# A change to a kernel

A Trainium2 kernel in raw Bass. Each change is traced through the code before it is run; then its result is given, and at the end why.

## The inputs

From the reference program:

~~~python
kernel_name = 'mk_hybrid_d1_jaxref_r8_ef65d2'
~~~

The reference program's inputs, by name, type and shape:

~~~text
L0_attn_a_x: float32 [4, 512, 128]
L0_attn_a_w_qkv: float32 [128, 384]
L0_attn_a_b_qkv: float32 [384]
L0_attn_a_w_proj: float32 [128, 128]
L0_attn_a_b_proj: float32 [128]
L0_attn_b_Wq: float32 [128, 128]
L0_attn_b_bq: float32 [128]
L0_attn_b_Wd: float32 [128, 32]
L0_attn_b_bd: float32 [32]
L0_attn_b_Wu: float32 [32, 256]
L0_attn_b_bu: float32 [256]
L0_attn_b_Wo: float32 [128, 128]
L0_attn_b_bo: float32 [128]
L0_ffn_wqkv: float32 [2, 128, 1536]
L0_ffn_q_scale: float32 [2, 64]
L0_ffn_k_scale: float32 [2, 64]
L0_ffn_wo: float32 [2, 512, 128]
L0_ffn_ln_g: float32 [2, 128]
L0_ffn_ln_b: float32 [2, 128]
L0_ffn_w1: float32 [2, 128, 682]
L0_ffn_b1: float32 [2, 682]
L0_ffn_w2: float32 [2, 341, 128]
L0_ffn_b2: float32 [2, 128]
~~~

## The kernel

This version passes the check below. Parts that the changes do not touch are left out, as marked.

~~~python
from contextlib import ExitStack
import numpy as np
import concourse.bass as bass
from concourse import mybir
F32 = mybir.dt.float32
F32R = mybir.dt.float32r
BF16 = mybir.dt.bfloat16
ACT = mybir.ActivationFunctionType
ALU = mybir.AluOpType
AX_X = mybir.AxisListType.X
P = 128
T = 512
NB = 2
BANKS = 8
HA, DA = 16, 8
# ... lines 16 to 18 left out
HW, DW, WIN = 8, 64, 64
PAIRS = HW // 2
SPAN = P + WIN
HID = 341
# ... lines 23 to 26 left out
_WIDTHS = [("ident", P), ("mean", P), ("cosq", T), ("sinq", T), ("cosk", T), ("sink", T),
# ... lines 28 to 38 left out
def constants():
# ... lines 40 to 45 left out
    col("mean")[:] = 1.0 / P
# ... lines 47 to 51 left out
    scale = base[None, :] ** ((t - T // 2) / np.float32(WIN // 2))[:, None]
    freqs, scale = (np.concatenate([a, a], -1).T for a in (freqs, scale))
    cos, sin = np.cos(freqs), np.sin(freqs)
    sin = sin * np.where(np.arange(DW) < DW // 2, -1, 1)[:, None]
    for name, table in (("cosq", cos * scale), ("sinq", sin * scale), ("cosk", cos / scale), ("sink", sin / scale)):
# ... lines 57 to 98 left out
def build(nc, a, out):
    x_d = a["L0_attn_a_x"]
    B = x_d.shape[0]
    with ExitStack() as top:
        def sb(name, shape, dt=F32, ctx=top):
            return ctx.enter_context(nc.sbuf_tensor(name, shape, dt))
        psum = top.enter_context(nc.psum_tensor("psum", [P, BANKS, T], F32))
        const = sb("const", [P, CONST_COLS])
        constb = sb("constb", [P, CONSTB_COLS], BF16)
        spread_w = sb("spread_w", [P, SPREAD_COLS], F32R)
        X = sb("X", [P, NB, T])
        Y = sb("Y", [P, NB, T])
        H = sb("H", [P, NB, T])
        eps = sb("eps", [P, 1])
        wa = sb("wa", [P, 3 * P])
        wpa = sb("wpa", [P, P])
        bqk = sb("bqk", [P, 3])
        bpa = sb("bpa", [P, 1])
        wq_b = sb("wq_b", [P, P])
        bq_b = sb("bq_b", [P, 1])
        wd_b = sb("wd_b", [P, 32])
        bd_b = sb("bd_b", [32, 1])
        wu_b = sb("wu_b", [33, 2 * P])
        wo_b = sb("wo_b", [P, P])
        bo_b = sb("bo_b", [P, 1])
        wqkv = sb("wqkv", [P, 3 * T])
        wo = sb("wo", [P, PAIRS, P])
        w1 = sb("w1", [P, 2 * HID])
        w2 = sb("w2", [P, 3, P])
        b1 = sb("b1", [P, 6])
        vecs = sb("vecs", [P, 3])
        qks = sb("qks", [P, 4])
        def cst(name, lo=0, n=None):
            s, e = CONST[name]
            return const[:, s + lo:e if n is None else s + lo + n]
        def cstb(name, lo=0, n=None):
            s, e = CONSTB[name]
            return constb[:, s + lo:e if n is None else s + lo + n]
        ident, mean_w = cst("ident"), cst("mean")
        def load_layer(sp, layer, sem):
            def row(name):
# ... lines 140 to 145 stand in the diff
                *((b1[0:w, 3 * part + i:3 * part + i + 1],
                   row("L0_ffn_b1")[:, HID * part + lo:HID * part + lo + w].rearrange("a (p c) -> (a p) c", c=1))
                  for part in range(2) for i, (lo, w) in enumerate(HID_BLOCKS)),
                (vecs[:, 0:1], row("L0_ffn_ln_g").rearrange("a (p c) -> (a p) c", c=1)),
                (vecs[:, 1:2], row("L0_ffn_ln_b").rearrange("a (p c) -> (a p) c", c=1)),
                (vecs[:, 2:3], row("L0_ffn_b2").rearrange("a (p c) -> (a p) c", c=1)),
            ):
                sp.dma_start(dst, src).then_inc(sem, 16)
                n += 16
            return n
        def load_layer_attention(sp, layer, sem):
# ... lines 157 to 164 stand in the diff
                    pieces.append((qks[DW * h:DW * h + DW, at:at + 1], v))
                    for s in range(2):
                        dst = DW * h + 32 * s
                        pieces.append((qks[dst:dst + 32, at + 2:at + 3], v[32 * (1 - s):32 * (1 - s) + 32, :]))
            for dst, src in pieces:
                sp.dma_start(dst, src).then_inc(sem, 16)
                n += 16
            return n
        parts_d = nc.dram_tensor("parts", [NB, 2, 3, P, T], BF16).ap()
        minus_ones = nc.dram_tensor("minus_ones", [1, HA, T], BF16).ap()
        s = Phase(nc, "load")
        casting = ExitStack()
        constb_f = casting.enter_context(nc.sbuf_tensor("constb_f", [P, CONSTB_COLS + SPREAD_COLS], F32))
        minus = casting.enter_context(nc.sbuf_tensor("minus", [HA, T], BF16))
        block = nc.Block()
        with block:
            @block.vector
            def _(dve):
                nc.vector.memset(minus[:, :], -1.0).then_inc(s("minus"), 1)
                dve.wait_ge(s("tables"), 16)
                nc.vector.tensor_copy(constb[:, :], constb_f[:, 0:CONSTB_COLS]).then_inc(s("tables_cast"), 1)
                nc.vector.tensor_copy(spread_w[:, :], constb_f[:, CONSTB_COLS:]).then_inc(s("tables_cast"), 1)
            @block.sync
            def _(sp):
                n = 0
                sp.dma_start(constb_f[:, :], a["constb"]).then_inc(s("tables"), 16)
                sp.wait_ge(s("minus"), 1)
                sp.dma_start(minus_ones[0], minus[:, :]).then_inc(s("loaded"), 16)
                n += 16
                wu = a["L0_attn_b_Wu"].rearrange("r (h c d) -> c r h d", c=2, d=DA)
                bu = a["L0_attn_b_bu"].rearrange("(o h c d) -> c o h d", o=1, c=2, d=DA)
                def column(v):
                    return v.rearrange("(p c) -> p c", c=1)
                for dst, src in (
                    (const[:, :], a["const"]),
                    (wa[:, :], a["L0_attn_a_w_qkv"]), (wpa[:, :], a["L0_attn_a_w_proj"]),
                    *((bqk[:, i:i + 1], column(a["L0_attn_a_b_qkv"][P * i:P * i + P])) for i in range(3)),
                    (bpa[:, :], column(a["L0_attn_a_b_proj"])),
                    (wq_b[:, :], a["L0_attn_b_Wq"]), (bq_b[:, :], column(a["L0_attn_b_bq"])),
                    (wd_b[:, :], a["L0_attn_b_Wd"]), (bd_b[:, :], column(a["L0_attn_b_bd"])),
                    (wu_b[0:32, 0:P].rearrange("r (h d) -> r h d", d=DA), wu[0]),
                    (wu_b[0:32, P:2 * P].rearrange("r (h d) -> r h d", d=DA), wu[1]),
                    (wu_b[32:33, 0:P].rearrange("r (h d) -> r h d", d=DA), bu[0]),
                    (wu_b[32:33, P:2 * P].rearrange("r (h d) -> r h d", d=DA), bu[1]),
                    (wo_b[:, :], a["L0_attn_b_Wo"]), (bo_b[:, :], column(a["L0_attn_b_bo"])),
# ... lines 210 to 216 stand in the diff
            def _(pool):
                nc.gpsimd.memset(eps[:, :], LN_EPS).then_inc(s("eps"), 1)
                pool.wait_ge(s("eps"), 1)
        s.close()
        casting.close()
        g = Kept()
        g.psum, g.X, g.Y, g.H, g.eps, g.cst = psum, X, Y, H, eps, cst
        g.cstb, g.ident, g.mean_w, g.x_d, g.wa, g.wpa = cstb, ident, mean_w, x_d, wa, wpa
        g.bqk, g.bpa, g.wq_b, g.bq_b, g.wd_b, g.bd_b = bqk, bpa, wq_b, bq_b, wd_b, bd_b
# ... lines 226 to 231 stand in the diff
                feed_forward(nc, g, layer, 0)
            attention_b(nc, g)
            with nc.Fori(0, 2) as layer:
                feed_forward(nc, g, layer, 1)
            store(nc, g, out, pair)
def shift_dve(nc, s, g, n):
    nc.vector.tensor_copy(g.H[0:64, n, :], g.Y[0:64, n, :])
    nc.vector.tensor_copy(g.H[64:P, n, 1:T], g.Y[64:P, n, 0:T - 1])
    nc.vector.memset(g.H[64:P, n, 0:1], 0.0).then_inc(s("shifted"), 1)
def attention_a(nc, a, g, pair):
    psum, X, Y, eps, cst, ident, mean_w = g.psum, g.X, g.Y, g.eps, g.cst, g.ident, g.mean_w
    wa, wpa, bqk, bpa, x_d, parts_d = g.wa, g.wpa, g.bqk, g.bpa, g.x_d, g.parts_d
    with ExitStack() as ctx:
        def sb(name, shape, dt=F32):
            return ctx.enter_context(nc.sbuf_tensor(name, shape, dt))
        QS = sb("QS", [P, NB, HA, T], BF16)
        KS = sb("KS", [P, NB, HA, T], BF16)
        VA = sb("VA", [P, NB, 4, HA, 16])
        OC = sb("OC", [P, NB, 4, T])
        with ExitStack() as prep:
            def sp_(name, shape, dt=F32):
                return prep.enter_context(nc.sbuf_tensor(name, shape, dt))
            XT = sp_("XT", [P, NB, 4, P])
            XC = sp_("XC", [P, NB, T])
            SQ = sp_("SQ", [P, NB, T])
            SD = sp_("SD", [P, NB, T])
            RS = sp_("RS", [P, NB, T])
            QF = sp_("QF", [P, NB, 2, T])
            PRT = sp_("PRT", [P, NB, 2, 3, T], BF16)
            R1 = sp_("R1", [P, NB, 2, T])
            s = Phase(nc, "a1")
            block = nc.Block()
            with block:
                @block.sync
                def _(sp):
                    for n in range(NB):
                        src = x_d[bass.ds(pair * NB + n, 1)].rearrange("a (t p) d -> p (a t) d", p=P)
                        sp.dma_start(XT[:, n, :, :], src).then_inc(s(f"x_loaded{n}"), 16)
                    for n in range(NB):
                        for w in range(2):
                            sp.wait_ge(s("split"), 2 * n + w + 1)
                            sp.dma_start(parts_d[n, w].rearrange("c (p) t -> p c t", p=P),
                                         PRT[:, n, w, :, :]).then_inc(s(f"parts_out{n}{w}"), 16)
                    sp.wait_ge(s("stacks_zero"), NB * 3)
                    for n in range(NB):
                        for w, dst in ((0, QS), (1, KS)):
                            sp.wait_ge(s(f"parts_out{n}{w}"), 16)
                            for i in range(3):
                                for j in range(3):
                                    part, slot = (i, 3 * i + j) if w == 0 else (j, 3 * i + j)
                                    src = parts_d[n, w, part].rearrange("(h d) t -> d h t", d=DA)
                                    sp.dma_start(dst[DA * slot:DA * slot + DA, n, :, :], src)\
                                      .then_inc(s("stacked"), 16)
                    for n in range(NB):
                        sp.dma_start(KS[GUARD_ROW:GUARD_ROW + 1, n, :, :],
                                     g.minus_ones).then_inc(s("stacked"), 16)
                    sp.wait_ge(s("stacked"), 16 * (NB * 2 * SLOTS + NB))
# ... lines 289 to 369 left out
        with ExitStack() as main:
# ... lines 371 to 382 left out
            with block:
                @block.tensor
                def _(pe):
                    def scores(unit, j):
# ... lines 387 to 429 left out
                    for u in range(LAG):
                        for j in range(2):
                            scores(u, j)
                    turn_maxima(0)
                    for u in range(UNITS):
                        ahead = u + LAG < UNITS
                        if ahead:
                            scores(u + LAG, 0)
# ... lines 438 to 440 left out
                        if ahead:
                            scores(u + LAG, 1)
# ... lines 443 to 470 left out
                def _(sp):
                    for u in range(UNITS):
                        n, h = where(u)
                        sp.wait_ge(s("row_made"), u + 1)
                        for j in range(2):
                            sp.dma_start(QS[GUARD_ROW:GUARD_ROW + 1, n, h + j, :], MROW[j:j + 1, u % 4, :])\
                              .then_inc(s(f"row_in{u % 4}"), 16)
                @block.scalar
                def _(act):
# ... lines 480 to 483 left out
                    for u in range(UNITS):
                        for j in range(2):
# ... lines 486 to 488 left out
                            for half in range(2):
                                i = head * 2 + half
                                act.wait_ge(s("scored_by_key"), i + 1)
                                nc.scalar.activation(PT[:, head % 8, 2 * half:2 * half + 2, :],
                                                     psum[:, SLOT[i % 2][0]:SLOT[i % 2][1] + 1, :], ACT.Exp,
                                                     scale=float(DA) ** -0.5).then_inc(s("exped"), 1)
# ... lines 495 to 498 left out
        with ExitStack() as tail:
# ... lines 500 to 506 left out
            with block:
# ... lines 508 to 527 left out
                def _(dve):
# ... lines 529 to 541 left out
                                                       scalar=bpa[:, 0:1], in1=X[:, n, :],
                                                       op0=ALU.add, op1=ALU.add).then_inc(s("x_new"), 1)
                    norm_dve(nc, dve, s, g, bufs)
                    for n in range(NB):
                        dve.wait_ge(s("y_new"), n + 1)
                        shift_dve(nc, s, g, n)
            s.close()
def ln_buffers(alloc):
    return {k: alloc("ln_" + k, [P, NB, T]) for k in ("centered", "squared", "sd", "recip")}
def norm_pe(nc, pe, s, g, b):
    psum, X, mean_w = g.psum, g.X, g.mean_w
    for n in range(NB):
        pe.wait_ge(s("x_new"), n + 1)
        nc.tensor.matmul(psum[:, 4 * n, :], mean_w, X[:, n, :], start=True, stop=True).then_inc(s("ln_mean"), 1)
    for n in range(NB):
        pe.wait_ge(s("ln_squared"), n + 1)
        nc.tensor.matmul(psum[:, 4 * n + 3, :], mean_w, b["squared"][:, n, :], start=True, stop=True)\
          .then_inc(s("ln_var"), 1)
def norm_act(nc, act, s, g, b):
    psum, eps = g.psum, g.eps
    for n in range(NB):
        act.wait_ge(s("ln_centered"), n + 1)
        nc.scalar.activation(b["squared"][:, n, :], b["centered"][:, n, :], ACT.Square).then_inc(s("ln_squared"), 1)
    for n in range(NB):
        act.wait_ge(s("ln_var"), n + 1)
        nc.scalar.activation(b["sd"][:, n, :], psum[:, 4 * n + 3, :], ACT.Sqrt, bias=eps[:, 0:1])\
          .then_inc(s("ln_sd"), 1)
def norm_dve(nc, dve, s, g, b):
    psum, X, Y = g.psum, g.X, g.Y
    for n in range(NB):
        dve.wait_ge(s("ln_mean"), n + 1)
        nc.vector.tensor_tensor(b["centered"][:, n, :], X[:, n, :], psum[:, 4 * n, :], ALU.subtract)\
          .then_inc(s("ln_centered"), 1)
    for n in range(NB):
        dve.wait_ge(s("ln_sd"), n + 1)
        nc.vector.reciprocal(b["recip"][:, n, :], b["sd"][:, n, :]).then_inc(s("ln_recip"), 1)
        dve.wait_ge(s("ln_recip"), n + 1)
# ... lines 579 to 601 stand in the diff
    wqkv, wo, w1, w2, b1, vecs, qks = g.wqkv, g.wo, g.w1, g.w2, g.b1, g.vecs, g.qks
    BLOCKS = 2 * PAIRS
    SQUARES = 6
    plan = feed_forward_schedule()
    order = []
    for stage, *i in plan:
        if stage == "project":
            order += [("main", *i), ("rot", *i)]
        elif stage == "ssq" and i[1] == 0:
            order += [("ssq", i[0])]
        elif stage in ("value", "wo", "mean", "var", "w2"):
            order += [(stage, *i)]
        elif stage == "spread":
            order += [("spread", i[0], 2 * i[1] + w) for w in range(2)]
        elif stage in ("scores", "by_key"):
            order += [(stage, *i, j, half) for j in range(2) for half in range(2)]
        elif stage == "sums":
            order += [("den", *i), ("num", *i)]
        elif stage == "w1":
            order += [("gate", *i), ("up", *i)]
    at = {use: i for i, use in enumerate(order)}
    def bank(*use):
        return at[use] % BANKS
    def last_read(use):
        kind, *i = use
        if kind in ("main", "rot"):
            return "rotated", BLOCKS * i[0] + i[1] + 1
        if kind == "value":
            return "v_copied", 4 * i[0] + i[1] + 1
        if kind == "spread":
            return "qk_ready", BLOCKS * i[0] + i[1] + 1
        if kind in ("scores", "by_key"):
            return "maxed" if kind == "scores" else "exped", 4 * i[0] + 2 * i[1] + i[2] + 1
        if kind in ("gate", "up"):
            return "hidden", 3 * i[0] + i[1] + 1
        return {"ssq": "sd", "den": "den_refined", "num": "o_ready", "wo": "y_mid", "mean": "ln_centered",
                "var": "ln_sd", "w2": "y_new"}[kind], i[0] + 1
    with ExitStack() as ctx:
        def sb(name, shape, dt=F32):
            return ctx.enter_context(nc.sbuf_tensor(f"f{call}_{name}", shape, dt))
        WR = sb("WR", [P, 2 * T])
        QZ = sb("QZ", [P, NB, HW, T])
        QB = sb("QB", [P, NB, HW, T], BF16)
        K = sb("K", [P, NB, PAIRS, T])
        KB = sb("KB", [P, NB, PAIRS, WIN + T], BF16)
        V = sb("V", [P, NB, 4, T])
        O = sb("O", [P, NB, PAIRS, T])
        SQ = sb("SQ", [P, SQUARES, T])
        R = sb("R", [P, T])
        RH = sb("RH", [P, T], F32R)
        RL = sb("RL", [P, T], F32R)
        MIX = sb("MIX", [P, 2, 2, T])
        PT = sb("PT", [P, 4, 4 * SPAN])
        M = sb("M", [P, 4, 4])
        D = sb("D", [P, 4, 4, P], BF16)
        RD = sb("RD", [P, 2, T])
        def centered(n):
            return K[:, n, 0, :]
        def ln_squared(n):
            return K[:, n, 1, :]
        def ln_sd(n):
            return K[:, n, 2, :]
        def hidden(n, part, blk):
            return QZ[:, n, 3 * part + blk, :]
        s = Phase(nc, f"f{call}")
        block = nc.Block()
# ... lines 668 to 680 stand in the diff
                for n in range(NB):
                    for j in range(2):
                        other = slice(DW * (1 - j), DW * (1 - j) + DW)
                        nc.gpsimd.memset(QZ[other, n, j:HW:2, :], 0.0).then_inc(s("zeroed"), 1)
                        pool.wait_ge(s("zeroed"), 3 * n + j + 1)
                    nc.gpsimd.memset(KB[:, n, :, 0:WIN], 0.0).then_inc(s("zeroed"), 1)
                    pool.wait_ge(s("zeroed"), 3 * n + 3)
                for stage, *i in plan:
                    if stage == "project":
                        n, b = i
                        pool.wait_ge(s("rotated"), BLOCKS * n + b + 1)
                        dst = K[:, n, b // 2, :] if b % 2 else O[:, n, b // 2, :]
                        nc.gpsimd.tensor_tensor(dst, MIX[:, b % 2, 0, :], MIX[:, b % 2, 1, :], ALU.add)\
                          .then_inc(s("rotation_added"), 1)
                    elif stage == "scores":
                        for j in range(2):
                            head = 2 * i[0] + j
                            pool.wait_ge(s("maxed"), 2 * head + 2)
                            if head >= 4:
                                pool.wait_ge(s("by_key"), 2 * (head - 4) + 2)
                            nc.gpsimd.tensor_tensor(
                                D[:, head % 4, :, :],
                                cstb("ident")[:, None, :].to_broadcast([P, 4, P]),
                                M[:, head % 4, :, None].to_broadcast([P, 4, P]), ALU.mult).then_inc(s("diag"), 1)
            @block.tensor
            def _(pe):
                def take(*use):
                    i = at[use]
                    if i >= BANKS:
                        name, value = last_read(order[i - BANKS])
                        pe.wait_ge(s(name), value)
                    return psum[:, i % BANKS, :]
                def project(n, b):
                    col = P * (PAIRS * (b % 2) + b // 2)
                    nc.tensor.matmul(take("main", n, b), wqkv[:, col:col + P], H[:, n, :],
                                     start=True, stop=True).then_inc(s("main"), 1)
# ... lines 717 to 720 left out
                def ssq(n, part):
                    if part == 0:
                        take("ssq", n)
                        blocks = range(0, SQUARES)
                    else:
                        blocks = range(SQUARES, BLOCKS)
                    dst = psum[:, bank("ssq", n), :]
                    pe.wait_ge(s("squared"), BLOCKS * n + blocks[-1] + 1)
# ... lines 729 to 734 left out
                    last.then_inc(s("ssq"), 1)
                def value(n, t):
                    nc.tensor.matmul(take("value", n, t), H[:, n, P * t:P * t + P], wqkv[:, 2 * T:3 * T],
                                     start=True, stop=True).then_inc(s("value"), 1)
                def spread(n, c):
                    pe.wait_ge(s("norm_split"), n + 1)
                    for w in range(2):
                        dst = take("spread", n, 2 * c + w)
                        rows = g.spread_w[:, P * (2 * c + w):P * (2 * c + w) + P]
                        nc.tensor.matmul(dst, rows, RH[:, :], start=True, stop=False)
                        nc.tensor.matmul(dst, rows, RL[:, :], start=False, stop=True).then_inc(s("spread"), 1)
                def scores(i):
                    n, c = i // PAIRS, i % PAIRS
                    pe.wait_ge(s("cast"), BLOCKS * n + 2 * c + 2)
                    for j in range(2):
                        for half in range(2):
                            dst = take("scores", i, j, half)
# ... lines 752 to 758 left out
                            last.then_inc(s("scores"), 1)
                def by_key(i):
                    n, c = i // PAIRS, i % PAIRS
                    for j in range(2):
                        head = 2 * i + j
                        pe.wait_ge(s("diag"), head + 1)
                        for half in range(2):
                            dst = take("by_key", i, j, half)
# ... lines 767 to 771 left out
                                                 QZ[:, n, 2 * c + j, P * tile:P * tile + width],
                                                 start=True, stop=False)
                                nc.tensor.matmul(part, cstb("ident"), cstb("mask_k", 0, width),
                                                 start=False, stop=False)
                                diag = D[:, head % 4, :, :].rearrange("p a b -> p (a b)")
                                last = nc.tensor.matmul(part, cstb("minus1"), diag[:, P * tile:P * tile + width],
                                                        start=False, stop=True)
                            last.then_inc(s("by_key"), 1)
                def sums(i):
                    n, c = i // PAIRS, i % PAIRS
                    pe.wait_ge(s("exped"), 4 * i + 4)
                    for kind in ("den", "num"):
                        dst = take(kind, i)
                        for tile in range(4):
                            width = min(SPAN, T - P * tile)
                            for j in range(2):
                                weights = (V[:, n, tile, DW * (2 * c + j):DW * (2 * c + j) + DW] if kind == "num"
                                           else cst("ones"))
                                last = nc.tensor.matmul(
                                    dst[DW * j:DW * j + DW, P * tile:P * tile + width], weights,
                                    PT[:, (2 * i + j) % 4, SPAN * tile:SPAN * tile + width],
                                    start=(tile == 0), stop=(tile == 3), skip_group_check=True)
                        last.then_inc(s(kind), 1)
                for stage, *i in plan:
                    if stage == "project":
                        project(*i)
                    elif stage == "ssq":
                        ssq(*i)
                    elif stage == "value":
                        value(*i)
                    elif stage == "spread":
                        spread(*i)
                    elif stage == "scores":
                        scores(*i)
                    elif stage == "by_key":
                        by_key(*i)
                    elif stage == "sums":
# ... lines 809 to 814 stand in the diff
                            last = nc.tensor.matmul(dst, wo[:, c, :], O[:, n, c, :], start=(c == 0),
                                                    stop=(c == PAIRS - 1))
# ... lines 817 to 823 stand in the diff
                        n = i[0]
                        pe.wait_ge(s("ln_squared"), n + 1)
                        nc.tensor.matmul(take("var", n), g.mean_w, ln_squared(n), start=True, stop=True)\
                          .then_inc(s("var"), 1)
                    elif stage == "w1":
                        n, blk = i
                        lo, w = HID_BLOCKS[blk]
                        pe.wait_ge(s("ln_done"), n + 1)
                        for kind, first in (("gate", HID), ("up", 0)):
                            nc.tensor.matmul(take(kind, n, blk)[0:w, :], w1[:, first + lo:first + lo + w],
                                             H[:, n, :], start=True, stop=True).then_inc(s(kind), 1)
                    elif stage == "w2":
                        n = i[0]
                        dst = take("w2", n)
                        for blk, (lo, w) in enumerate(HID_BLOCKS):
                            pe.wait_ge(s("hidden"), 3 * n + blk + 1)
                            last = nc.tensor.matmul(dst, w2[0:w, blk, :], hidden(n, 1, blk)[0:w, :],
                                                    start=(blk == 0), stop=(blk == 2))
                        last.then_inc(s("w2"), 1)
            @block.scalar
            def _(act):
                for stage, *i in plan:
                    if stage == "project":
                        n, b = i
                        act.wait_ge(s("main"), BLOCKS * n + b + 1)
                        if n or b >= SQUARES:
                            act.wait_ge(s("ssq"), 2 * n + 1 if b >= SQUARES else 2 * n)
                        nc.scalar.activation(SQ[:, b % SQUARES, :], psum[:, bank("main", n, b), :], ACT.Square)\
                          .then_inc(s("squared"), 1)
                    elif stage == "ssq" and i[1] == 1:
                        n = i[0]
                        act.wait_ge(s("ssq"), 2 * n + 2)
                        if n:
                            act.wait_ge(s("norm_split"), n)
                        nc.scalar.activation(R[:, :], psum[:, bank("ssq", n), :], ACT.Sqrt).then_inc(s("sd"), 1)
                        nc.scalar.preload_act_table_set(EXP_AND_LN)
                    elif stage == "value":
                        n, t = i
                        act.wait_ge(s("value"), 4 * n + t + 1)
                        nc.scalar.activation(V[:, n, t, :], psum[:, bank("value", n, t), :], ACT.Copy)\
                          .then_inc(s("v_copied"), 1)
                    elif stage == "by_key":
                        i = i[0]
                        for j in range(2):
                            if i >= 2:
                                act.wait_ge(s("num"), i - 1)
                            for half in range(2):
                                act.wait_ge(s("by_key"), 4 * i + 2 * j + half + 1)
                                width = SPAN + min(SPAN, T - P * (2 * half + 1))
                                nc.scalar.activation(
                                    PT[:, (2 * i + j) % 4, 2 * SPAN * half:2 * SPAN * half + width],
                                    psum[:, bank("by_key", i, j, half), 0:width], ACT.Exp, scale=8.0)\
                                  .then_inc(s("exped"), 1)
                    elif stage == "sums":
                        i = i[0]
                        act.wait_ge(s("den"), i + 1)
                        if i >= 2:
                            act.wait_ge(s("o_ready"), i - 1)
                        nc.scalar.activation(RD[:, i % 2, :], psum[:, bank("den", i), :], ACT.Ln)\
                          .then_inc(s("den_log"), 1)
                        act.wait_ge(s("den_log"), i + 1)
                        nc.scalar.activation(RD[:, i % 2, :], RD[:, i % 2, :], ACT.Exp, scale=-1.0)\
                          .then_inc(s("den_recip"), 1)
                    elif stage == "mean":
                        n = i[0]
                        act.wait_ge(s("ln_centered"), n + 1)
                        nc.scalar.activation(ln_squared(n), centered(n), ACT.Square).then_inc(s("ln_squared"), 1)
                    elif stage == "var":
                        n = i[0]
                        act.wait_ge(s("var"), n + 1)
                        nc.scalar.activation(ln_sd(n), psum[:, bank("var", n), :], ACT.Sqrt,
                                             bias=eps[:, 0:1]).then_inc(s("ln_sd"), 1)
                        if n == 0:
                            nc.scalar.preload_act_table_set(EXP_AND_LN)
# ... lines 898 to 903 stand in the diff
            @block.vector
            def _(dve):
                heads = wqkv[:, 0:2 * T].rearrange("p (h s d) -> p h s d", s=2, d=DW // 2)
                swapped = WR[:, :].rearrange("p (h s d) -> p h s d", s=2, d=DW // 2)
                for part in range(2):
                    last = nc.vector.tensor_copy(swapped[:, :, part, :], heads[:, :, 1 - part, :])
                last.then_inc(s("swapped"), 1)
                def rotate(n, b):
                    i, w = BLOCKS * n + b, b % 2
                    if i >= 2:
                        dve.wait_ge(s("rotation_added"), i - 1)
                    dve.wait_ge(s("squared"), i + 1)
                    nc.vector.scalar_tensor_tensor(
                        out=MIX[:, b % 2, 0, :], in0=psum[:, bank("main", n, b), :], scalar=qks[:, w:w + 1],
                        in1=cst("cosk" if w else "cosq"), op0=ALU.mult, op1=ALU.mult)
                    dve.wait_ge(s("rot"), i + 1)
                    nc.vector.scalar_tensor_tensor(
                        out=MIX[:, b % 2, 1, :], in0=psum[:, bank("rot", n, b), :], scalar=qks[:, w + 2:w + 3],
                        in1=cst("sink" if w else "sinq"), op0=ALU.mult, op1=ALU.mult).then_inc(s("rotated"), 1)
                def norm(n):
                    dve.wait_ge(s("sd"), n + 1)
                    nc.vector.tensor_scalar(R[:, :], R[:, :], 1e-12, None, ALU.max).then_inc(s("clipped"), 1)
                    dve.wait_ge(s("clipped"), n + 1)
                    nc.vector.reciprocal(R[:, :], R[:, :]).then_inc(s("norm_recip"), 1)
                    dve.wait_ge(s("norm_recip"), n + 1)
                    if n:
                        dve.wait_ge(s("spread"), BLOCKS * n)
                    nc.vector.tensor_copy(RH[:, :], R[:, :]).then_inc(s("norm_high"), 1)
                    dve.wait_ge(s("norm_high"), n + 1)
                    nc.vector.tensor_tensor(RL[:, :], R[:, :], RH[:, :].bitcast(F32), ALU.subtract)\
                      .then_inc(s("norm_split"), 1)
                def normalise(n, c):
                    for w in range(2):
                        i = BLOCKS * n + 2 * c + w
                        dve.wait_ge(s("spread"), i + 1)
                        dve.wait_ge(s("rotation_added"), i + 1)
                        if i == 0:
                            dve.wait_ge(s("zeroed"), 3 * NB)
                        r = psum[:, bank("spread", n, 2 * c + w), :]
# ... lines 943 to 954 left out
                def maxima(i):
                    for j in range(2):
# ... lines 957 to 959 left out
                        for half in range(2):
                            dve.wait_ge(s("scores"), 2 * head + half + 1)
                            nc.vector.tensor_reduce(
                                M[:, head % 4, 2 * half:2 * half + 2],
                                psum[:, bank("scores", i, j, half), 0:2 * SPAN].rearrange("p (k x) -> p k x", k=2),
                                AX_X, ALU.max).then_inc(s("maxed"), 1)
                def divide(i):
                    n, c = i // PAIRS, i % PAIRS
                    dve.wait_ge(s("den_recip"), i + 1)
                    nc.vector.tensor_tensor(O[:, n, c, :], psum[:, bank("den", i), :], RD[:, i % 2, :],
                                            ALU.mult).then_inc(s("den_refined"), 1)
                    dve.wait_ge(s("den_refined"), i + 1)
                    nc.vector.scalar_tensor_tensor(out=RD[:, i % 2, :], in0=O[:, n, c, :], scalar=-2.0,
                                                   in1=RD[:, i % 2, :], op0=ALU.add, op1=ALU.mult)\
                      .then_inc(s("minus_recip"), 1)
                    dve.wait_ge(s("minus_recip"), i + 1)
                    dve.wait_ge(s("num"), i + 1)
                    nc.vector.tensor_tensor(O[:, n, c, :], psum[:, bank("num", i), :], RD[:, i % 2, :],
                                            ALU.mult).then_inc(s("o_ready"), 1)
                for stage, *i in plan:
                    if stage == "project":
                        rotate(*i)
                    elif stage == "norm":
                        norm(*i)
                    elif stage == "spread":
                        normalise(*i)
                    elif stage == "scores":
                        maxima(*i)
                    elif stage == "divide":
                        divide(*i)
                    elif stage == "wo":
                        n = i[0]
                        dve.wait_ge(s("wo"), n + 1)
                        nc.vector.tensor_tensor(Y[:, n, :], Y[:, n, :], psum[:, bank("wo", n), :], ALU.subtract)\
                          .then_inc(s("y_mid"), 1)
                        dve.wait_ge(s("y_mid"), n + 1)
                        shift_dve(nc, s, g, n)
                    elif stage == "mean":
                        n = i[0]
                        dve.wait_ge(s("mean"), n + 1)
                        nc.vector.tensor_tensor(centered(n), H[:, n, :], psum[:, bank("mean", n), :], ALU.subtract)\
# ... lines 1001 to 1006 stand in the diff
                        nc.vector.scalar_tensor_tensor(out=H[:, n, :], in0=centered(n), scalar=vecs[:, 0:1],
                                                       in1=ln_sd(n), op0=ALU.mult, op1=ALU.mult)\
                          .then_inc(s("ln_scaled"), 1)
                        dve.wait_ge(s("ln_scaled"), n + 1)
                        nc.vector.tensor_scalar(H[:, n, :], H[:, n, :], vecs[:, 1:2], None, ALU.add)\
                          .then_inc(s("ln_done"), 1)
                    elif stage == "w1":
                        n, blk = i
                        w = HID_BLOCKS[blk][1]
                        dve.wait_ge(s("up"), 3 * n + blk + 1)
                        dve.wait_ge(s("gated"), 3 * n + blk + 1)
                        nc.vector.scalar_tensor_tensor(
                            out=hidden(n, 1, blk)[0:w, :], in0=psum[0:w, bank("up", n, blk), :],
                            scalar=b1[0:w, blk:blk + 1], in1=hidden(n, 0, blk)[0:w, :],
                            op0=ALU.add, op1=ALU.mult).then_inc(s("hidden"), 1)
                    elif stage == "w2":
                        n = i[0]
                        dve.wait_ge(s("w2"), n + 1)
                        nc.vector.scalar_tensor_tensor(out=Y[:, n, :], in0=psum[:, bank("w2", n), :],
                                                       scalar=vecs[:, 2:3], in1=Y[:, n, :],
                                                       op0=ALU.add, op1=ALU.add).then_inc(s("y_new"), 1)
                        dve.wait_ge(s("y_new"), n + 1)
                        shift_dve(nc, s, g, n)
        s.close()
def attention_b(nc, g):
    psum, X, Y, cst = g.psum, g.X, g.Y, g.cst
    with ExitStack() as ctx:
        def sb(name, shape, dt=F32):
            return ctx.enter_context(nc.sbuf_tensor("b_" + name, shape, dt))
        first = ln_buffers(lambda name, *rest: sb("1" + name, *rest))
        second = ln_buffers(lambda name, *rest: sb("2" + name, *rest))
        Q = sb("Q", [P, NB, T])
        NEG = sb("NEG", [P, NB, T])
        E = sb("E", [P, NB, T])
        LAT = sb("LAT", [33, NB, T])
        KT = sb("KT", [P, NB, 4, P])
# ... lines 1043 to 1050 left out
        with block:
# ... lines 1052 to 1059 left out
            def _(pe):
                norm_pe(nc, pe, s, g, first)
                for n in range(NB):
                    pe.wait_ge(s("y_new"), n + 1)
# ... lines 1064 to 1164 left out
        with block:
# ... lines 1166 to 1172 left out
            def _(dve):
# ... lines 1174 to 1176 left out
                for n in range(NB):
                    dve.wait_ge(s("y_new"), n + 1)
                    shift_dve(nc, s, g, n)
        s.close()
def store(nc, g, out, pair):
    psum, X, Y = g.psum, g.X, g.Y
    with ExitStack() as ctx:
# ... lines 1184 to 1186 left out
        with block:
# ... lines 1188 to 1205 left out
            def _(sp):
                for n in range(NB):
                    sp.wait_ge(s("copied"), n + 1)
                    dst = out[bass.ds(pair * NB + n, 1)].rearrange("a (t p) d -> p (a t) d", p=P)
                    sp.dma_start(dst, OUT[:, n, :, :]).then_inc(s("stored"), 16)
                sp.wait_ge(s("stored"), 16 * NB)
        s.close()
def kernel(**inputs):
# ... lines 1214 to 1216 left out
    arrays = {name: np.ascontiguousarray(a) for name, a in inputs.items()}
# ... lines 1218 to 1220 left out
    args = {name: nc.dram_tensor(name + "_dram", a.shape, mybir.dt.from_np(a.dtype), kind="ExternalInput").ap()
            for name, a in arrays.items()}
# ... lines 1223 to 1225 left out
    r = run_bass_kernel_spmd(nc, [{name + "_dram": a for name, a in arrays.items()}], core_ids=[0])
    return r.results[0]["out_dram"]
~~~

## The check

Each version is built for the chip and then run in the instruction-level simulator with its race detector on. The run must end, and the outputs must be finite and agree with the reference within bounds. A version can fail by a data race, a semaphore race, a deadlock, NaN or inf, wrong values, a read of memory that it has not written, or a refusal by the build. The simulator fills memory that was never written with NaN and refuses most reads of bytes that still belong to an earlier tile.

## Change 1, to the kernel above

~~~diff
--- before.py
+++ after.py
@@ -140,6 +140,7 @@
                 return a[name][bass.ds(layer, 1)]
             n = 0
             for dst, src in (
+                (wo[:, :, :], row("L0_ffn_wo").rearrange("a (c p) n -> p (a c) n", p=P)),
                 (w1[:, :], row("L0_ffn_w1").rearrange("a p n -> (a p) n")),
                 (w2[:, 0:2, :], row("L0_ffn_w2")[:, 0:256, :].rearrange("a (c p) n -> p (a c) n", p=P)),
                 (w2[0:HID - 256, 2, :], row("L0_ffn_w2")[:, 256:HID, :].rearrange("a p n -> (a p) n")),
@@ -157,8 +158,7 @@
             def row(name):
                 return a[name][bass.ds(layer, 1)]
             n = 0
-            pieces = [(wqkv[:, :], row("L0_ffn_wqkv").rearrange("a p n -> (a p) n")),
-                      (wo[:, :, :], row("L0_ffn_wo").rearrange("a (c p) n -> p (a c) n", p=P))]
+            pieces = [(wqkv[:, :], row("L0_ffn_wqkv").rearrange("a p n -> (a p) n"))]
             for at, name in ((0, "L0_ffn_q_scale"), (1, "L0_ffn_k_scale")):
                 v = row(name).rearrange("a (p c) -> (a p) c", c=1)
                 for h in range(2):
@@ -210,7 +210,6 @@
                 ):
                     sp.dma_start(dst, src).then_inc(s("loaded"), 16)
                     n += 16
-                n += load_layer(sp, 0, s("loaded"))
                 n += load_layer_attention(sp, 0, s("loaded"))
                 sp.wait_ge(s("loaded"), n)
             @block.gpsimd
@@ -226,6 +225,7 @@
         g.wu_b, g.wo_b, g.bo_b, g.wqkv, g.wo, g.w1 = wu_b, wo_b, bo_b, wqkv, wo, w1
         g.w2, g.b1, g.vecs, g.qks, g.load_layer, g.load_layer_attention = w2, b1, vecs, qks, load_layer, load_layer_attention
         g.parts_d, g.minus_ones, g.spread_w = parts_d, minus_ones, spread_w
+        g.LATE_WEIGHTS = 16 * 13
         with nc.Fori(0, B // NB) as pair:
             attention_a(nc, a, g, pair)
             with nc.Fori(0, 2) as layer:
@@ -579,23 +579,23 @@
         nc.vector.tensor_tensor(Y[:, n, :], b["centered"][:, n, :], b["recip"][:, n, :], ALU.mult)\
           .then_inc(s("y_new"), 1)
 def feed_forward_schedule():
-    plan = [("project", 0, b) for b in range(6)] + [("ssq", 0, 0)]
-    plan += [("project", 0, 6), ("project", 0, 7), ("ssq", 0, 1)]
-    plan += [("value", 0, t) for t in range(4)]
-    plan += [("norm", 0), ("project", 1, 0), ("project", 1, 1)]
-    plan += [("spread", 0, 0), ("spread", 0, 1), ("scores", 0)]
-    plan += [("scores", 1), ("project", 1, 2), ("by_key", 0), ("spread", 0, 2)]
-    plan += [("scores", 2), ("project", 1, 3), ("project", 1, 4), ("by_key", 1), ("spread", 0, 3), ("sums", 0)]
-    plan += [("scores", 3), ("divide", 0), ("project", 1, 5), ("by_key", 2), ("ssq", 1, 0),
-             ("project", 1, 6), ("project", 1, 7), ("sums", 1), ("ssq", 1, 1)]
-    plan += [("divide", 1), ("value", 1, 0), ("value", 1, 1), ("by_key", 3), ("norm", 1),
-             ("value", 1, 2), ("value", 1, 3), ("sums", 2), ("spread", 1, 0), ("spread", 1, 1), ("divide", 2), ("scores", 4)]
-    plan += [("scores", 5), ("sums", 3), ("by_key", 4), ("spread", 1, 2), ("divide", 3)]
-    plan += [("scores", 6), ("wo", 0), ("by_key", 5), ("spread", 1, 3), ("sums", 4), ("mean", 0)]
-    plan += [("scores", 7), ("divide", 4), ("by_key", 6), ("sums", 5), ("var", 0)]
-    plan += [("divide", 5), ("by_key", 7), ("scale", 0), ("sums", 6), ("divide", 6), ("sums", 7), ("w1", 0, 0),
-             ("divide", 7), ("w1", 0, 1), ("w1", 0, 2), ("w2", 0), ("wo", 1), ("mean", 1), ("var", 1), ("scale", 1)]
-    plan += [("w1", 1, blk) for blk in range(3)] + [("w2", 1)]
+    def each(stage, n, items):
+        return [(stage, n, i) for i in items]
+    plan = each("project", 0, range(6)) + [("ssq", 0, 0)] + each("project", 0, (6, 7)) + [("ssq", 0, 1)]
+    plan += each("value", 0, range(4)) + [("norm", 0)] + each("project", 1, (0, 1))
+    plan += each("spread", 0, (0, 1)) + [("project", 1, 2), ("scores", 0), ("spread", 0, 2)]
+    plan += [("scores", 1), ("project", 1, 3), ("by_key", 0), ("spread", 0, 3)]
+    plan += [("scores", 2), ("project", 1, 4), ("by_key", 1), ("project", 1, 5), ("sums", 0), ("divide", 0)]
+    plan += [("scores", 3), ("ssq", 1, 0), ("project", 1, 6), ("project", 1, 7), ("ssq", 1, 1), ("norm", 1),
+             ("by_key", 2), ("sums", 1), ("divide", 1)]
+    plan += each("value", 1, range(4)) + [("spread", 1, 0), ("by_key", 3), ("spread", 1, 1), ("scores", 4),
+                                          ("sums", 2), ("divide", 2)]
+    plan += [("scores", 5), ("spread", 1, 2), ("by_key", 4), ("sums", 3), ("divide", 3)]
+    plan += [("scores", 6), ("spread", 1, 3), ("by_key", 5), ("wo", 0), ("sums", 4), ("divide", 4)]
+    plan += [("scores", 7), ("mean", 0), ("by_key", 6), ("sums", 5), ("var", 0), ("divide", 5)]
+    plan += [("by_key", 7), ("scale", 0), ("sums", 6), ("divide", 6), ("sums", 7)] + each("w1", 0, (0, 1))
+    plan += [("divide", 7), ("wo", 1), ("w1", 0, 2), ("mean", 1), ("w2", 0), ("var", 1), ("scale", 1)]
+    plan += each("w1", 1, range(3)) + [("w2", 1)]
     return plan
 def feed_forward(nc, g, layer, call):
     psum, Y, H, eps, cst, cstb = g.psum, g.Y, g.H, g.eps, g.cst, g.cstb
@@ -668,13 +668,12 @@
         with block:
             @block.sync
             def _(sp):
+                loads = g.load_layer(sp, layer, s("weights"))
+                assert loads == g.LATE_WEIGHTS
                 sp.wait_ge(s("value"), 4 * NB)
                 sp.wait_ge(s("swapped"), 1)
-                sp.wait_ge(s("wo"), NB)
+                sp.wait_ge(s("rotated"), BLOCKS * NB)
                 loads = g.load_layer_attention(sp, 1 - layer, s("next_layer"))
-                sp.wait_ge(s("w2"), NB)
-                sp.wait_ge(s("y_new"), NB)
-                loads += g.load_layer(sp, 1 - layer, s("next_layer"))
                 sp.wait_ge(s("next_layer"), loads)
             @block.gpsimd
             def _(pool):
@@ -809,6 +808,7 @@
                         sums(*i)
                     elif stage == "wo":
                         n = i[0]
+                        pe.wait_ge(s("weights"), g.LATE_WEIGHTS)
                         pe.wait_ge(s("o_ready"), PAIRS * (n + 1))
                         dst = take("wo", n)
                         for c in range(PAIRS):
@@ -817,7 +817,7 @@
                         last.then_inc(s("wo"), 1)
                     elif stage == "mean":
                         n = i[0]
-                        pe.wait_ge(s("shifted"), 2 * n + 1)
+                        pe.wait_ge(s("shifted"), n + 1)
                         nc.tensor.matmul(take("mean", n), g.mean_w, H[:, n, :], start=True, stop=True)\
                           .then_inc(s("mean"), 1)
                     elif stage == "var":
@@ -898,6 +898,7 @@
                     elif stage == "w1":
                         n, blk = i
                         w = HID_BLOCKS[blk][1]
+                        act.wait_ge(s("weights"), g.LATE_WEIGHTS)
                         act.wait_ge(s("gate"), 3 * n + blk + 1)
                         nc.scalar.activation(hidden(n, 0, blk)[0:w, :], psum[0:w, bank("gate", n, blk), :],
                                              ACT.Gelu, bias=b1[0:w, 3 + blk:4 + blk]).then_inc(s("gated"), 1)
@@ -1001,6 +1002,7 @@
                           .then_inc(s("ln_centered"), 1)
                     elif stage == "scale":
                         n = i[0]
+                        dve.wait_ge(s("weights"), g.LATE_WEIGHTS)
                         dve.wait_ge(s("ln_sd"), n + 1)
                         nc.vector.reciprocal(ln_sd(n), ln_sd(n)).then_inc(s("ln_recip"), 1)
                         dve.wait_ge(s("ln_recip"), n + 1)
~~~

### Trace

1. Hunks in order.
- `load_layer` gains `wo`; `load_layer_attention` loses it.
- The load phase drops `load_layer(sp, 0, ...)`.
- `g.LATE_WEIGHTS = 16 * 13` is added.
- `feed_forward_schedule` is rewritten. That changes PSUM banks, because `bank` is `at[use] % BANKS`.
- SP loads the late weights at phase start on `weights`. The next-layer load waits on `rotated` instead of `wo`, and the trailing late load goes.
- PE `wo` waits on `weights`.
- PE `mean` waits `shifted` for n+1, not 2n+1.
- ACT `w1` and DVE `scale` wait on `weights`.

2. Does the constant match? `load_layer` issues wo 1, w1 1, w2 2, b1 2*3 = 6 and vecs 3, which is 13 DMAs and 208 increments. The assertion holds, and 208 is the sum of all full increments. The Trainium skill (DMA) warns that partial counts say nothing when DMAs share a semaphore; a wait for the complete total leaves no such gap.

3. Who writes each late weight before its first read?
- `wo`: PE waits 208 at `("wo", 0)`. The PE reads of `w1` and `w2` come later in the same queue.
- `b1`: ACT waits 208 before each Gelu.
- `vecs` and DVE's `b1`: DVE waits 208 at `("scale", 0)`, ahead of `("w1", 0, 0)` and `("w2", 0)`.

None is read earlier in the printed code. Layer values: an iteration now loads `layer` for late weights and `1 - layer` for attention weights. Call 0 starts with attention layer 0 from the load phase, fetches 1, then fetches 0 again for call 1. That is correct.

4. Can the late loads overwrite weights in use? They are issued at the head of a phase's block. The last readers are in the preceding feed-forward phase, before its block ended and `s.close()`. SP no longer waits for its `weights` DMAs, but PE, ACT and DVE each wait 208 inside the block, so none is in flight at its end.

5. Attention weights. `wqkv` is read by `project`, `value` and DVE's swap copy. `value` reaches 8 only after `("value", 1, 3)`, which follows `("project", 1, 7)` on PE, and matmuls complete in program order. `swapped` covers the copy. `qks` is read in `rotate`; `rotated` is incremented once per block by the second instruction, giving 16 = `BLOCKS * NB`. DVE is strict FIFO, so the first operation has also read its scalar. Lines 943-954 of `normalise` are left out; the printed code uses all four `qks` columns in `rotate`. `wo` left this load, so its old wait is not needed.

6. The `shifted` count. `shift_dve` increments once per call. In the old plan DVE ran wo 0, w2 0, wo 1, so mean 1 needed 3. The new plan has wo 0, then wo 1, mean 1, w2 0. Counts are 1 after wo 0 and 2 after wo 1; w2 0 makes 3, after mean 1 on DVE. `n + 1` gives 1 and 2. Keeping 3 would have stuck PE ahead of w2 0; the new value is right.

7. Bank order by hand, first part. Project 0,0-5 takes 0-11, ssq 0 is 12, project 0,6-7 is 13-16, values 17-20. Project 1,0-1 is 21-24, spread 0,0-1 is 25-28, project 1,2 is 29-30, scores 0 is 31-34, spread 0,2 is 35-36, scores 1 is 37-40, project 1,3 is 41-42, by_key 0 is 43-46, spread 0,3 is 47-48, scores 2 is 49-52, project 1,4 is 53-54, by_key 1 is 55-58, project 1,5 is 59-60, sums 0 is 61-62, scores 3 is 63-66.
Is any wait for a later stage? Use 20 waits `sd` 1, which follows ssq 0,1. Scores 0 waits `rotated` 10 and `qk_ready` 1-2, earlier on DVE. By_key 0 waits `qk_ready` 5-6 and `maxed` 5-6: spread 0,2 and scores 1 are earlier. Scores 3 waits `exped` 5-8, from by_key 1. All point backwards.

8. Middle part. ssq 1 is 67, project 1,6-7 is 68-71, by_key 2 is 72-75, sums 1 is 76-77, values 78-81, spread 1,0 is 82-83, by_key 3 is 84-87, spread 1,1 is 88-89, scores 4 is 90-93, sums 2 is 94-95. Use 69 displaces den 0 and waits `den_refined` 1, from divide 0 before scores 3. Bank 3 holds ssq 1 across both halves; its next user is 75, waiting `sd` 2, which ACT makes before its by_key 2. By_key 3's uses 84 and 85 wait `den_refined` 2 and `o_ready` 2, from divide 1. It closes.

9. Last part. Scores 5 is 96-99, spread 1,2 100-101, by_key 4 102-105, sums 3 106-107, scores 6 108-111, spread 1,3 112-113, by_key 5 114-117, wo 0 118, sums 4 119-120, scores 7 121-124, mean 0 125, by_key 6 126-129, sums 5 130-131, var 0 132, by_key 7 133-136, sums 6 137-138, sums 7 139-140, w1 0,0-1 141-144, wo 1 145, w1 0,2 146-147, mean 1 148, w2 0 149, var 1 150, w1 1 151-156, w2 1 157.
Use 126 waits `y_mid` 1, 133 `ln_centered` 1, 140 `ln_sd` 1, 145 `den_refined` 7, 147 `den_refined` 8, 148 `o_ready` 8, 149 `hidden` 1, 153 `y_mid` 2, 156 `ln_centered` 2, 157 `y_new` 1. Each producer stage stands earlier in the plan.

10. Could w1 0,1 before divide 7 cycle? DVE waits `gated` 2 before divide 7. ACT has finished sums 7 (it needs `o_ready` 6, divide 5) before its w1, and PE issues w1 0,0 and 0,1 before waiting `o_ready` 8 at wo 1. Their `ln_done` 1 comes from scale 0, before divide 6. No cycle.

11. Other rings.
- PT: by_key i waits `num` i-1, and sums i-2 precedes by_key i for i = 2..7.
- D: Pool's scores i needs by_key i-2; by_key 0 precedes scores 2, by_key 3 precedes scores 5, and by_key 5 precedes scores 7.
- RH/RL: norm 1 waits `spread` 8; all four n = 0 spreads precede it.
- SQ: project 1,6 waits `ssq` 3, and ssq 1,0 precedes it. ssq 1,0 needs `squared` 14, with blocks 1,0-5 earlier.
- Each scores i has its spread earlier in the plan, for `cast`.

12. Reused storage. `hidden(0, ...)` overwrites `QZ` of n = 0; Gelu waits for a gate matmul behind by_key 7 on PE. `centered(1)` overwrites `K[:, 1, 0, :]`; DVE waits `mean` 2, also behind by_key 7. The wo 1 shift writes `H[:, 1]`, whose project and value reads precede wo on PE. The w2 0 shift writes `H[:, 0]` after `w2` 1, behind all w1 0 reads. `O[:, 1, :]` is complete at `o_ready` 8.

13. Nothing found fails. The riskiest new access is the mean 1 matmul reading `H[:, 1]` under the lowered count; the plan's wo 1 before w2 0, with `pe.wait_ge(s("shifted"), n + 1)`, closes it. Residual doubt lies in left-out lines, mainly those of `normalise`. The forecast is that the version passes.

Verdict before the run: it passes the check (chance of passing: 91 in 100).

### Result

The version passed the check.

## Why change 1 passed

A near version deadlocked:

~~~text
DeadlockException: Deadlock detected!
simulate(): machine quiescent with 13 timeline(s) still parked — deadlock:
  Core 0: PE waits for DVE, DVE waits for PE.
  The program has branches, so an instruction said to be still to come may never run.
  Core 0: PE is stuck at I-2659 (EventSemaphore, just before kernel.py:821): f0_shifted (Sem186) is 2 and must be >= 3. DVE I-3188 (Memset, kernel.py:240) adds 1 on each pass of its loop, and DVE is stuck in that loop at I-3252; 3 more instructions would add to it.
  Core 0: DVE is stuck at I-3252 (TensorTensor, kernel.py:1001): f0_mean (Sem187) is 1 and must be >= 2. PE I-2515 (Matmult, kernel.py:821) a
~~~

From that version to this one:

~~~diff
--- before.py
+++ after.py
@@ -818,5 +818,5 @@
                     elif stage == "mean":
                         n = i[0]
-                        pe.wait_ge(s("shifted"), 2 * n + 1)
+                        pe.wait_ge(s("shifted"), n + 1)
                         nc.tensor.matmul(take("mean", n), g.mean_w, H[:, n, :], start=True, stop=True)\
                           .then_inc(s("mean"), 1)
~~~

The change is most exposed at `("mean", 1)`. The new plan has `("wo", 1), ("w1", 0, 2), ("mean", 1), ("w2", 0)`, and `shift_dve` increments `shifted` once per call. On the Vector queue the calls come from wo 0, wo 1, w2 0 and w2 1. When Tensor reaches mean 1, exactly two increments can have arrived. The line `pe.wait_ge(s("shifted"), n + 1)` asks for 2. The second increment follows the wo 1 shift, so `H[:, 1]` is written before the matmul reads it.

The near version kept `2 * n + 1`, which asks for 3. Its message says `f0_shifted` is 2 and must be >= 3, while DVE stands at the `centered` subtraction with `f0_mean` 1 and needing 2. The third increment comes from the w2 0 shift, which DVE runs only after that subtraction. It also needs the w2 0 matmuls, which stand behind mean 1 on Tensor. The cycle therefore closes. In the old plan w2 0 stood before wo 1, so 3 was the right count there.

The rule comes from the code: a cumulative wait must count the increments up to the one it needs, in the new order.

The late weights hold as well: 13 DMAs give 208, and each printed consumer waits for the full total.

The trace in hindsight. The forecast was right. Step 6 decided it: it counted 1 after wo 0, 2 after wo 1 and 3 only after w2 0, and said that 3 "would have stuck PE ahead of w2 0", which the near version's message shows. A recount of the bank order gives uses 0 to 157 as written, the displaced uses 126, 133, 140, 145, 147, 148, 149, 153, 156 and 157 match, and 13 loads give 208. Step 5 touches the left-out lines of `normalise` and step 13 names them as the residual doubt; the pass settles that doubt for the simulator only. How the chip behaves is not run.

To carry over. When a static schedule is reordered, recount every wait on a cumulative semaphore that several stages increment, at the wait's new place in the plan. A threshold that was exact in the old order can demand an increment that now stands behind the waiter.
